# A change to a kernel

A Trainium2 kernel in raw Bass. Each change is traced through the code before it is run; then its result is given, and at the end why.

## The inputs

From the reference program:

~~~python
kernel_name = 'mk_dlrm_tower_d1_rec_r8_baf3f6'
~~~

The reference program's inputs, by name, type and shape:

~~~text
dense_ctx: float32 [512, 16]
ids: int32 [512, 39]
tbl_0: float32 [125000, 16]
tbl_1: float32 [1250, 16]
tbl_2: float32 [125000, 16]
tbl_3: float32 [125000, 16]
tbl_4: float32 [1000, 16]
tbl_5: float32 [1000, 16]
tbl_6: float32 [1000, 16]
tbl_7: float32 [12500, 16]
tbl_8: float32 [125000, 16]
tbl_9: float32 [125000, 16]
tbl_10: float32 [125000, 16]
tbl_11: float32 [1000, 16]
tbl_12: float32 [1250, 16]
tbl_13: float32 [12500, 16]
tbl_14: float32 [125000, 16]
tbl_15: float32 [125000, 16]
tbl_16: float32 [1000, 16]
tbl_17: float32 [1250, 16]
tbl_18: float32 [12500, 16]
tbl_19: float32 [1250, 16]
tbl_20: float32 [1250, 16]
tbl_21: float32 [1250, 16]
tbl_22: float32 [12500, 16]
tbl_23: float32 [125000, 16]
tbl_24: float32 [12500, 16]
tbl_25: float32 [12500, 16]
tbl_26: float32 [1000, 16]
tbl_27: float32 [1250, 16]
tbl_28: float32 [1000, 16]
tbl_29: float32 [12500, 16]
tbl_30: float32 [1000, 16]
tbl_31: float32 [1000, 16]
tbl_32: float32 [125000, 16]
tbl_33: float32 [125000, 16]
tbl_34: float32 [1000, 16]
tbl_35: float32 [1250, 16]
tbl_36: float32 [125000, 16]
tbl_37: float32 [12500, 16]
tbl_38: float32 [12500, 16]
W_top1: float32 [272, 512]
b_top1: float32 [512]
W_top2: float32 [512, 256]
b_top2: float32 [256]
W_top3: float32 [256, 1]
L0_rec_W0: float32 [128, 1521]
L0_rec_W1: float32 [128, 4992]
~~~

## The kernel

This version passes the check below.

~~~python
from contextlib import ExitStack
import numpy as np
import concourse.bass as bass
from concourse import mybir
F32 = mybir.dt.float32
F32R = mybir.dt.float32r
I32 = mybir.dt.int32
ALU = mybir.AluOpType
ACT = mybir.ActivationFunctionType
P = 128
B, F, D, H = 512, 39, 16, 128
M1, M2, DENSE = 512, 256, 16
TILES = B // P
CB = 512 // D
COLS = P // CB
NG, GB = 4, 8
GF = F + 1
CHUNKS = 6
LEFT = F * (F + 1) // 2 - CHUNKS * P
STEPS = 4
SLOTS = COLS * STEPS
SPLIT = 2 * F
PARTS = 3
PF = F // PARTS
LAST = STEPS - 1
LROWS = 96
def base_fields():
    extra = list(range(LEFT, LEFT + P - 3 * F))
    return [p % 32 for p in range(96)] + [32 + (p % 7) for p in range(21)] + extra
def pair_tables():
    base = base_fields()
    want = [CHUNKS * base.count(v) + (v < LEFT) for v in range(F)]
    out = [{v} | {(v + s) % F for s in range(1, F // 2 + 1)} for v in range(F)]
    while True:
        over = [v for v in range(F) if len(out[v]) > want[v]]
        if not over:
            break
        came, queue = {over[0]: None}, [over[0]]
        for v in queue:
            if len(out[v]) < want[v]:
                break
            for w in sorted(out[v]):
                if w not in came:
                    came[w] = v
                    queue.append(w)
        while came[v] is not None:
            out[came[v]].remove(v)
            out[v].add(came[v])
            v = came[v]
    left = {v: sorted(out[v] - {v})[0] for v in range(LEFT)}
    rest = {v: sorted(out[v] - ({left[v]} if v in left else set())) for v in range(F)}
    partner = [[rest[base[p]].pop(0) for p in range(P)] for _ in range(CHUNKS)]
    return partner, left
def t_uses(first):
    uses = [("base", 0)] + ([] if first else [("xT", -2)])
    for c in range(COLS):
        if c + 1 < COLS:
            uses.append(("base", c + 1))
        uses.append(("tr", c))
        if c + 1 < COLS and not (first and c == 0):
            uses.append(("xT", c - 1))
    return uses
T_FIRST, T_LATER, T_END = t_uses(True), t_uses(False), [("xT", -2), ("xT", -1)]
def count(tile, per_tile, k):
    return k if tile is None else tile * per_tile + (per_tile + k)
def t_count(tile, use):
    if tile is None:
        return T_FIRST.index(use) + 1
    uses = T_END if isinstance(tile, int) else T_LATER
    return tile * len(T_LATER) + (len(T_FIRST) + uses.index(use) + 1)
def build(nc, ids, dense_t, sel, ident, ones_col, w0a, w0b, w1, wt1, wt2, wt3, b1, b2, tables, out):
    ctx = ExitStack()
    with ctx:
        def sb(name, shape, dt=F32):
            return ctx.enter_context(nc.sbuf_tensor(name, shape, dt))
        def ps(name, shape):
            return ctx.enter_context(nc.psum_tensor(name, shape, F32))
        def sem(name):
            return ctx.enter_context(nc.semaphore(name))
        ids_sb = sb("ids_sb", [P, TILES * F], I32)
        idx = sb("idx", [P, F], I32)
        emb = sb("emb", [P, F * D])
        emb_split = sb("emb_split", [P, SPLIT, D])
        embT = sb("embT", [SPLIT, P, D], F32R)
        sel_r = sb("sel_r", [SPLIT, (CHUNKS + 2) * P], F32R)
        ident_sb = sb("ident_sb", [P, P])
        base_sb = sb("base_sb", [P, 2, 512])
        prod = sb("prod", [P, STEPS, 2, 512])
        prod_hi = sb("prod_hi", [P, STEPS, 2, 512], F32R)
        prod_lo = sb("prod_lo", [P, LAST, 2, 512], F32R)
        w0_hi = sb("w0_hi", [P, CHUNKS + 1, H], F32R)
        w0_lo = sb("w0_lo", [P, CHUNKS, H], F32R)
        w1_sb = sb("w1_sb", [P, F, H])
        x1_sb = sb("x1_sb", [P, 2, 512])
        x1T_hi = sb("x1T_hi", [P, NG, H], F32R)
        x1T_lo = sb("x1T_lo", [P, NG, H], F32R)
        e_rows = sb("e_rows", [P, NG, SPLIT])
        e_diag = [sb(f"e_diag{i}", [P, NG, 2, GB, GF], F32R) for i in range(2)]
        ones_sb = sb("ones_sb", [P, GB])
        gram_sb = sb("gram_sb", [P, GF, P])
        z1T = sb("z1T", [P, B])
        z2T = sb("z2T", [P, B])
        denseT = sb("denseT", [DENSE, B])
        wt1_sb = sb("wt1_sb", [P, 2, M1])
        wt1d_sb = sb("wt1d_sb", [DENSE, M1])
        wt2_sb = sb("wt2_sb", [P, M1 // P, M2])
        wt3_sb = sb("wt3_sb", [P, M2 // P])
        b1_sb = sb("b1_sb", [P, M1 // P])
        b2_sb = sb("b2_sb", [P, M2 // P])
        y_sb = sb("y_sb", [1, B])
        w0a_sb = prod[:, 0, :, :].rearrange("p a n -> p (a n)")[:, 0:(CHUNKS + 1) * H]
        w0b_sb = prod[:, 1, :, :].rearrange("p a n -> p (a n)")[:, 0:(CHUNKS + 1) * H]
        sel_sb = prod[0:SPLIT, 2, :, :].rearrange("p a n -> p (a n)")
        h1 = prod[:, 0:2, :, :].rearrange("p s a n -> p (s a) n")
        h2 = prod[:, 2, :, :]
        sel_ps = [ps(f"sel_ps{i}", [P, 2, 512]) for i in range(2)]
        x1_ps = ps("x1_ps", [P, 512])
        t_ps = ps("t_ps", [P, 512])
        gz_ps = [ps(f"gz_ps{i}", [P, 512]) for i in range(2)]
        z_ps = gz_ps[1]
        ids_in = sem("ids_in")
        consts_in = sem("consts_in")
        w1_in = sem("w1_in")
        tower_in = sem("tower_in")
        idx_ready = sem("idx_ready")
        look_up_begun = sem("look_up_begun")
        looked_up = [sem(f"looked_up{p}") for p in range(PARTS)]
        sel_ready = sem("sel_ready")
        w0_sum = sem("w0_sum")
        w0_hi_done = sem("w0_hi_done")
        w0_ready = sem("w0_ready")
        diag_zero = sem("diag_zero")
        diag_ready = sem("diag_ready")
        emb_hi_done = sem("emb_hi_done")
        emb_lo_done = sem("emb_lo_done")
        emb_turned = sem("emb_turned")
        embT_done = sem("embT_done")
        t_full = sem("t_full")
        xT_hi_done = sem("xT_hi_done")
        t_free = sem("t_free")
        sel_done = sem("sel_done")
        mult_done = sem("mult_done")
        hi_done = sem("hi_done")
        lo_done = sem("lo_done")
        main_done = sem("main_done")
        x1_taken = sem("x1_taken")
        diag_in = [sem(f"diag_in{i}") for i in range(2)]
        g_done = sem("g_done")
        g_taken = sem("g_taken")
        z_done = sem("z_done")
        z1_taken = sem("z1_taken")
        z2_taken = sem("z2_taken")
        h1_ps_done = sem("h1_ps_done")
        h1_done = sem("h1_done")
        h2_ps_done = sem("h2_ps_done")
        h2_done = sem("h2_done")
        y_ps_done = sem("y_ps_done")
        y_done = sem("y_done")
        y_out = sem("y_out")
        block = ctx.enter_context(nc.Block())
        @block.sync
        def _(sp):
            sp.dma_start(ids_sb[:, :].rearrange("p (t f) -> p t f", f=F),
                         ids.rearrange("(t p) f -> p t f", p=P)).then_inc(ids_in, 16)
            sp.dma_start(sel_sb, sel).then_inc(consts_in, 16)
            sp.dma_start(w0a_sb, w0a).then_inc(consts_in, 16)
            sp.dma_start(w0b_sb, w0b).then_inc(consts_in, 16)
            sp.dma_start(ident_sb[:, :], ident).then_inc(consts_in, 16)
            sp.dma_start(ones_sb[:, :], ones_col).then_inc(consts_in, 16)
            sp.dma_start(w1_sb[:, :, :], w1).then_inc(w1_in, 16)
            sp.dma_start(denseT[:, :], dense_t).then_inc(tower_in, 16)
            sp.dma_start(wt1_sb[:, :, :], wt1[0:2 * P, :].rearrange("(k p) n -> p k n", p=P)).then_inc(tower_in, 16)
            sp.dma_start(wt1d_sb[:, :], wt1[2 * P:2 * P + DENSE, :]).then_inc(tower_in, 16)
            sp.dma_start(wt2_sb[:, :, :], wt2.rearrange("(k p) n -> p k n", p=P)).then_inc(tower_in, 16)
            sp.dma_start(wt3_sb[:, :], wt3).then_inc(tower_in, 16)
            sp.dma_start(b1_sb[:, :], b1).then_inc(tower_in, 16)
            sp.dma_start(b2_sb[:, :], b2).then_inc(tower_in, 16)
            sp.wait_ge(diag_ready, 2)
            def diagonals(tile):
                for c in range(COLS):
                    sp.wait_ge(t_free, t_count(tile, ("tr", c)))
                    for g in range(GB):
                        rows = slice(g * D, (g + 1) * D)
                        sp.dma_start(e_diag[c % 2][rows, :, :, g, 0:F].bitcast(F32),
                                     e_rows[rows, :, :].rearrange("p n (s f) -> p n s f", s=2),
                                     ).then_inc(diag_in[c % 2], 16)
            diagonals(None)
            with sp.Fori(0, TILES - 1) as u:
                diagonals(u)
            sp.wait_ge(y_done, 1)
            sp.dma_start(out, y_sb[:, :]).then_inc(y_out, 16)
            sp.wait_ge(y_out, 16)
        @block.gpsimd
        def _(pool):
            pool.wait_ge(ids_in, 16)
            def look_up(tile):
                first = 0 if tile is None else (tile + 1) * F
                for p in range(PARTS):
                    if tile is not None:
                        pool.wait_ge(emb_lo_done, tile * PARTS + (p + 1))
                    nc.gpsimd.tensor_copy(idx[:, p * PF:(p + 1) * PF],
                                          ids_sb[:, bass.ds(first + p * PF, PF)]).then_inc(idx_ready, 1)
                    pool.wait_ge(idx_ready, count(tile, PARTS, p + 1))
                    pool.sem_inc(look_up_begun, 1)
                    for f in range(p * PF, (p + 1) * PF):
                        pool.indirect_dma_start(
                            emb[:, f * D:(f + 1) * D], None, tables[f],
                            bass.IndirectOffsetOnAxis(ap=idx[:, f:f + 1], axis=0),
                        ).then_inc(looked_up[p], 16)
            look_up(None)
            with pool.Fori(0, TILES - 1) as u:
                look_up(u)
        @block.tensor
        def _(pe):
            def selector(c):
                return sel_r[:, c * P:(c + 1) * P]
            def column(c):
                return embT[:, c * CB:(c + 1) * CB, :].rearrange("p b d -> p (b d)")
            def t_turn(tile, use):
                if tile is not None or use != T_FIRST[0]:
                    pe.wait_ge(t_free, t_count(tile, use) - 1)
            def transpose_emb(tile, q):
                if q == 0:
                    pe.wait_ge(emb_lo_done, count(tile, PARTS, PARTS))
                if tile is not None:
                    pe.wait_ge(mult_done, count(tile, SLOTS, q - 1))
                for k in range(8):
                    mm = nc.tensor.transpose(sel_ps[q][0:SPLIT, k // 4, (k % 4) * P:(k % 4 + 1) * P],
                                             emb_split[:, :, 8 * q + k], ident_sb[:, :])
                mm.then_inc(emb_turned, 1)
            def base_rows(tile, c):
                t_turn(tile, ("base", c))
                nc.tensor.matmul(t_ps[:, :], selector(0), column(c), start=True, stop=True).then_inc(t_full, 1)
            def emb_rows(tile, c):
                t_turn(tile, ("tr", c))
                for g in range(NG):
                    b0 = c * CB + g * GB
                    mm = nc.tensor.transpose(
                        t_ps[:, g * SPLIT:(g + 1) * SPLIT],
                        embT[:, b0:b0 + GB, :].rearrange("p b d -> p (b d)").bitcast(F32),
                        ident_sb[0:SPLIT, 0:SPLIT])
                mm.then_inc(t_full, 1)
            def transpose_x1(tile, c):
                t_turn(tile, ("xT", c))
                pe.wait_ge(x1_taken, count(tile, COLS, c + 1))
                for g in range(NG):
                    mm = nc.tensor.transpose(t_ps[:, g * P:(g + 1) * P], x1_sb[:, c % 2, g * P:(g + 1) * P],
                                             ident_sb[:, :])
                mm.then_inc(t_full, 1)
            def partners(tile, n):
                c, s = divmod(n, STEPS)
                if n >= 2:
                    pe.wait_ge(mult_done, count(tile, SLOTS, n - 1))
                if n == 0:
                    pe.wait_ge(embT_done, count(tile, 2, 2))
                    if tile is None:
                        pe.wait_ge(sel_ready, 1)
                if s < LAST:
                    for a in range(2):
                        mm = nc.tensor.matmul(sel_ps[s % 2][:, a, :], selector(1 + 2 * s + a), column(c),
                                              start=True, stop=True)
                else:
                    mm = nc.tensor.matmul(sel_ps[s % 2][0:LROWS, 0, :], selector(1 + CHUNKS)[:, 0:LROWS],
                                          column(c), start=True, stop=True)
                mm.then_inc(sel_done, 1)
            def main(tile, n):
                c, s = divmod(n, STEPS)
                if tile is None and n == 0:
                    pe.wait_ge(w0_ready, 1)
                if s == 0 and (tile is not None or c > 0):
                    pe.wait_ge(x1_taken, count(tile, COLS, c))
                pe.wait_ge(lo_done, count(tile, SLOTS, n + 1))
                if s < LAST:
                    for a in range(2):
                        k = 2 * s + a
                        hi, lo = prod_hi[:, s, a, :], prod_lo[:, s, a, :]
                        nc.tensor.matmul(x1_ps[:, :], w0_hi[:, k, :], hi, start=(k == 0), stop=False)
                        nc.tensor.matmul(x1_ps[:, :], w0_hi[:, k, :], lo, start=False, stop=False)
                        mm = nc.tensor.matmul(x1_ps[:, :], w0_lo[:, k, :], hi, start=False, stop=False)
                else:
                    mm = nc.tensor.matmul(x1_ps[:, :], w0_hi[0:LROWS, CHUNKS, :], prod_hi[0:LROWS, s, 0, :],
                                          start=False, stop=True)
                mm.then_inc(main_done, 1)
            def gram(tile, c, g):
                if g == 0:
                    pe.wait_ge(t_free, t_count(tile, ("xT", c)))
                    if c < 0:
                        pe.wait_ge(diag_in[c % 2], tile * (2 * 16 * GB) + 2 * 16 * GB)
                    else:
                        pe.wait_ge(diag_in[c % 2], count(tile, 2 * 16 * GB, 16 * GB * (c // 2 + 1)))
                if tile is not None or c > 0 or g > 1:
                    pe.wait_ge(g_taken, count(tile, SLOTS, NG * c + g - 1))
                if tile is not None and (c, g) == (0, 1):
                    pe.wait_ge(z2_taken, tile + 1)
                o = gz_ps[g % 2][:, 0:GB * GF]
                e_hi = e_diag[c % 2][:, g, 0, :, :].rearrange("p b f -> p (b f)")
                e_lo = e_diag[c % 2][:, g, 1, :, :].rearrange("p b f -> p (b f)")
                nc.tensor.matmul(o, x1T_hi[:, g, :], e_hi, start=True, stop=False)
                nc.tensor.matmul(o, x1T_hi[:, g, :], e_lo, start=False, stop=False)
                nc.tensor.matmul(o, x1T_lo[:, g, :], e_hi, start=False, stop=True).then_inc(g_done, 1)
            def layer2(tile, j0, j1):
                if j0 == 0:
                    pe.wait_ge(g_taken, count(tile, SLOTS, 0))
                for j in range(j0, j1):
                    mm = nc.tensor.matmul(z_ps[:, 0:P], w1_sb[:, j, :], gram_sb[:, j, :],
                                          start=(j == 0), stop=(j == F - 1))
                if j1 == F:
                    mm.then_inc(z_done, 1)
            def grams(tile, c, g):
                if tile is not None or c >= 0:
                    gram(tile, c, g)
                    gram(tile, c, g + 1)
            def do_tile(tile):
                later = tile is not None
                transpose_emb(tile, 0)
                if later:
                    main(tile, -2)
                transpose_emb(tile, 1)
                if later:
                    main(tile, -1)
                partners(tile, 0)
                base_rows(tile, 0)
                partners(tile, 1)
                if later:
                    transpose_x1(tile, -2)
                partners(tile, 2)
                for n in range(SLOTS - 2):
                    c, s = divmod(n, STEPS)
                    main(tile, n)
                    if n + 3 < SLOTS:
                        partners(tile, n + 3)
                    if s == 0:
                        if c + 1 < COLS:
                            base_rows(tile, c + 1)
                        grams(tile, *((c - 2, 0) if c != 1 else (-1, 2)))
                    if s == 1:
                        if c != 1:
                            grams(tile, c - 2, 2)
                        emb_rows(tile, c)
                    if s == 2 and (later or c > 0):
                        transpose_x1(tile, c - 1)
                    if n == 3:
                        grams(tile, -1, 0)
                    if later and n in (5, 6, 7):
                        layer2(tile, (n - 5) * F // 3, (n - 4) * F // 3)
            pe.wait_ge(consts_in, 80)
            do_tile(None)
            pe.wait_ge(w1_in, 16)
            with pe.Fori(0, TILES - 1) as u:
                do_tile(u)
            end = TILES - 1
            main(end, -2)
            transpose_x1(end, -2)
            main(end, -1)
            grams(end, -2, 0)
            grams(end, -2, 2)
            transpose_x1(end, -1)
            grams(end, -1, 0)
            grams(end, -1, 2)
            layer2(end, 0, F)
            pe.wait_ge(tower_in, 7 * 16)
            pe.wait_ge(z1_taken, TILES)
            pe.wait_ge(z2_taken, TILES)
            for m in range(M1 // P):
                o = sel_ps[m // 2][:, m % 2, :]
                cols = slice(m * P, (m + 1) * P)
                nc.tensor.matmul(o, wt1_sb[:, 0, cols], z1T[:, :], start=True, stop=False)
                nc.tensor.matmul(o, wt1_sb[:, 1, cols], z2T[:, :], start=False, stop=False)
                nc.tensor.matmul(o, wt1d_sb[:, cols], denseT[:, :], start=False, stop=True).then_inc(h1_ps_done, 1)
            for m in range(M2 // P):
                o = [x1_ps, gz_ps[0]][m]
                for k in range(M1 // P):
                    pe.wait_ge(h1_done, k + 1)
                    mm = nc.tensor.matmul(o[:, :], wt2_sb[:, k, m * P:(m + 1) * P], h1[:, k, :],
                                          start=(k == 0), stop=(k == M1 // P - 1))
                mm.then_inc(h2_ps_done, 1)
            for k in range(M2 // P):
                pe.wait_ge(h2_done, k + 1)
                mm = nc.tensor.matmul(t_ps[0:1, :], wt3_sb[:, k:k + 1], h2[:, k, :],
                                      start=(k == 0), stop=(k == M2 // P - 1))
            mm.then_inc(y_ps_done, 1)
        @block.scalar
        def _(act):
            def copy(o, i):
                return nc.scalar.activation(o, i, ACT.Copy)
            def split_emb(tile):
                for p in range(PARTS):
                    act.wait_ge(looked_up[p], count(tile, 16 * PF, 16 * PF))
                    fields = slice(p * PF, (p + 1) * PF)
                    copy(emb_split[:, fields, :].bitcast(F32R),
                         emb[:, p * PF * D:(p + 1) * PF * D].rearrange("p (f d) -> p f d", d=D),
                         ).then_inc(emb_hi_done, 1)
            def take_embT(tile, q):
                act.wait_ge(emb_turned, count(tile, 2, q + 1))
                copy(embT[:, :, 8 * q:8 * q + 8].rearrange("p b d -> p d b"),
                     sel_ps[q][0:SPLIT, :, :].rearrange("p a (d b) -> p (a d) b", d=4)).then_inc(embT_done, 1)
            def take_base(tile, c):
                act.wait_ge(t_full, t_count(tile, ("base", c)))
                if tile is not None or c >= 2:
                    act.wait_ge(mult_done, count(tile, SLOTS, STEPS * (c - 1)))
                copy(base_sb[:, c % 2, :], t_ps[:, :]).then_inc(t_free, 1)
            def take_emb_rows(tile, c):
                if c < 0:
                    act.wait_ge(t_full, t_count(tile, uses_of(tile)[0]) - 1)
                else:
                    act.wait_ge(t_full, t_count(tile, ("tr", c)))
                if tile is not None or c > 0:
                    if c == -1:
                        act.wait_ge(diag_in[0], tile * (2 * 16 * GB) + 2 * 16 * GB)
                    elif c % 2:
                        act.wait_ge(diag_in[0], count(tile, 2 * 16 * GB, 16 * GB * (c // 2 + 1)))
                    else:
                        act.wait_ge(diag_in[1], count(tile, 2 * 16 * GB, 16 * GB * (c // 2)))
                copy(e_rows[:, :, :].rearrange("p n f -> p (n f)"), t_ps[:, 0:NG * SPLIT]).then_inc(t_free, 1)
            def uses_of(tile):
                return T_END if isinstance(tile, int) else T_LATER
            def take_x1T(tile, c):
                act.wait_ge(t_full, t_count(tile, ("xT", c)))
                copy(x1T_hi[:, :, :].rearrange("p n h -> p (n h)"), t_ps[:, :]).then_inc(xT_hi_done, 1)
            def products_hi(tile, n):
                s = n % STEPS
                act.wait_ge(mult_done, count(tile, SLOTS, n + 1))
                if tile is not None or n >= STEPS:
                    act.wait_ge(main_done, count(tile, SLOTS, n - STEPS + 1))
                if s < LAST:
                    copy(prod_hi[:, s, :, :], prod[:, s, :, :]).then_inc(hi_done, 1)
                else:
                    copy(prod_hi[0:LROWS, s, 0, :], prod[0:LROWS, s, 0, :]).then_inc(hi_done, 1)
            def take_x1(tile, c):
                act.wait_ge(main_done, count(tile, SLOTS, STEPS * (c + 1)))
                copy(x1_sb[:, c % 2, :], x1_ps[:, :]).then_inc(x1_taken, 1)
            def take_gram(tile, c, g):
                act.wait_ge(g_done, count(tile, SLOTS, NG * c + g + 1))
                if tile is not None and c == 0 and g == 0:
                    act.wait_ge(z_done, tile + 1)
                    act.wait_ge(z1_taken, tile + 1)
                b0 = (c % COLS) * CB + g * GB
                copy(gram_sb[:, :, b0:b0 + GB].rearrange("p j b -> p b j"),
                     gz_ps[g % 2][:, 0:GB * GF].rearrange("p (b j) -> p b j", b=GB)).then_inc(g_taken, 1)
            def take_grams(tile, c, g):
                if tile is not None or c >= 0:
                    take_gram(tile, c, g)
                    take_gram(tile, c, g + 1)
            def do_tile(tile):
                later = tile is not None
                split_emb(tile)
                if later:
                    take_grams(tile, -3, 2)
                    take_emb_rows(tile, -1)
                    products_hi(tile, -1)
                take_embT(tile, 0)
                take_embT(tile, 1)
                if later:
                    take_x1(tile, -1)
                take_base(tile, 0)
                products_hi(tile, 0)
                if later:
                    take_x1T(tile, -2)
                for n in range(SLOTS - 2):
                    c, s = divmod(n, STEPS)
                    products_hi(tile, n + 1)
                    if n == 4:
                        take_grams(tile, -1, 0)
                    if s == 1:
                        if c + 1 < COLS:
                            take_base(tile, c + 1)
                        take_grams(tile, *((c - 2, 0) if c != 1 else (-1, 2)))
                    if s == 2:
                        if c != 1:
                            take_grams(tile, c - 2, 2)
                        take_emb_rows(tile, c)
                    if s == 3:
                        if later or c > 0:
                            take_x1T(tile, c - 1)
                        take_x1(tile, c)
            act.wait_ge(w0_sum, 1)
            copy(w0_hi[:, :, :].rearrange("p k h -> p (k h)"), w0a_sb).then_inc(w0_hi_done, 1)
            do_tile(None)
            with act.Fori(0, TILES - 1) as u:
                do_tile(u)
            end = TILES - 1
            take_grams(end, -3, 2)
            take_emb_rows(end, -1)
            products_hi(end, -1)
            take_x1T(end, -2)
            take_x1(end, -1)
            take_grams(end, -2, 0)
            take_grams(end, -2, 2)
            take_x1T(end, -1)
            take_grams(end, -1, 0)
            take_grams(end, -1, 2)
            act.wait_ge(tower_in, 7 * 16)
            for m in range(M1 // P):
                act.wait_ge(h1_ps_done, m + 1)
                nc.scalar.activation(h1[:, m, :], sel_ps[m // 2][:, m % 2, :], ACT.Relu,
                                     bias=b1_sb[:, m:m + 1]).then_inc(h1_done, 1)
            for m in range(M2 // P):
                act.wait_ge(h2_ps_done, m + 1)
                nc.scalar.activation(h2[:, m, :], [x1_ps, gz_ps[0]][m][:, :], ACT.Relu,
                                     bias=b2_sb[:, m:m + 1]).then_inc(h2_done, 1)
            act.wait_ge(y_ps_done, 1)
            copy(y_sb[:, :], t_ps[0:1, :]).then_inc(y_done, 1)
        @block.vector
        def _(dve):
            def subtract(o, whole, hi):
                return nc.vector.tensor_tensor(o, whole, hi, ALU.subtract)
            def split_emb(tile):
                for p in range(PARTS):
                    dve.wait_ge(emb_hi_done, count(tile, PARTS, p + 1))
                    subtract(emb_split[:, F + p * PF:F + (p + 1) * PF, :],
                             emb[:, p * PF * D:(p + 1) * PF * D].rearrange("p (f d) -> p f d", d=D),
                             emb_split[:, p * PF:(p + 1) * PF, :]).then_inc(emb_lo_done, 1)
            def multiply(tile, n):
                c, s = divmod(n, STEPS)
                dve.wait_ge(sel_done, count(tile, SLOTS, n + 1))
                if s == 0:
                    dve.wait_ge(t_free, t_count(tile, ("base", c)))
                if tile is not None or n >= STEPS:
                    dve.wait_ge(hi_done, count(tile, SLOTS, n - STEPS + 1))
                if s < LAST:
                    base = base_sb[:, c % 2, :].unsqueeze(1).to_broadcast([P, 2, 512])
                    nc.vector.tensor_tensor(prod[:, s, :, :], sel_ps[s % 2][:, :, :], base,
                                            ALU.mult).then_inc(mult_done, 1)
                else:
                    nc.vector.tensor_tensor(prod[0:LROWS, s, 0, :], sel_ps[s % 2][0:LROWS, 0, :],
                                            base_sb[0:LROWS, c % 2, :], ALU.mult).then_inc(mult_done, 1)
            def products_lo(tile, n):
                s = n % STEPS
                dve.wait_ge(hi_done, count(tile, SLOTS, n + 1))
                if tile is not None or n >= STEPS:
                    dve.wait_ge(main_done, count(tile, SLOTS, n - STEPS + 1))
                if s < LAST:
                    subtract(prod_lo[:, s, :, :], prod[:, s, :, :],
                             prod_hi[:, s, :, :].bitcast(F32)).then_inc(lo_done, 1)
                else:
                    subtract(prod_hi[32:64, s, 0, :], prod[32:64, s, 0, :],
                             prod_hi[32:64, s, 0, :].bitcast(F32)).then_inc(lo_done, 1)
            def take_x1T(tile, c):
                dve.wait_ge(xT_hi_done, count(tile, COLS, c + 1))
                subtract(x1T_lo[:, :, :].rearrange("p n h -> p (n h)"), t_ps[:, :],
                         x1T_hi[:, :, :].rearrange("p n h -> p (n h)").bitcast(F32)).then_inc(t_free, 1)
            def take_z(tile):
                dve.wait_ge(g_taken, count(tile, SLOTS, 0))
                nc.vector.tensor_copy(z1T[:, bass.ds(tile * P, P)], gram_sb[:, F, :]).then_inc(z1_taken, 1)
                dve.wait_ge(z_done, tile + 1)
                nc.vector.tensor_copy(z2T[:, bass.ds(tile * P, P)], z_ps[:, 0:P]).then_inc(z2_taken, 1)
            def do_tile(tile):
                later = tile is not None
                split_emb(tile)
                if later:
                    products_lo(tile, -1)
                multiply(tile, 0)
                multiply(tile, 1)
                products_lo(tile, 0)
                if later:
                    take_x1T(tile, -2)
                for n in range(SLOTS - 2):
                    c, s = divmod(n, STEPS)
                    multiply(tile, n + 2)
                    products_lo(tile, n + 1)
                    if s == 3 and (later or c > 0):
                        take_x1T(tile, c - 1)
                    if n == 7 and later:
                        take_z(tile)
            for i in range(2):
                nc.vector.memset(e_diag[i][:, :, :, :, :].bitcast(F32), 0.0).then_inc(diag_zero, 1)
            dve.wait_ge(consts_in, 80)
            nc.vector.tensor_copy(sel_r[:, :], sel_sb).then_inc(sel_ready, 1)
            nc.vector.tensor_tensor(w0a_sb, w0a_sb, w0b_sb, ALU.add).then_inc(w0_sum, 1)
            dve.wait_ge(diag_zero, 2)
            for i in range(2):
                for g in range(NG):
                    last = nc.vector.tensor_copy(e_diag[i][:, g, 0, :, F], ones_sb[:, :])
                last.then_inc(diag_ready, 1)
            dve.wait_ge(w0_hi_done, 1)
            n = CHUNKS * H
            subtract(w0_lo[:, :, :].rearrange("p k h -> p (k h)"), w0a_sb[:, 0:n],
                     w0_hi[:, 0:CHUNKS, :].rearrange("p k h -> p (k h)").bitcast(F32))
            subtract(w0_hi[64:96, CHUNKS, :], w0a_sb[64:96, n:n + H],
                     w0_hi[64:96, CHUNKS, :].bitcast(F32)).then_inc(w0_ready, 1)
            do_tile(None)
            with dve.Fori(0, TILES - 1) as u:
                do_tile(u)
            end = TILES - 1
            products_lo(end, -1)
            take_x1T(end, -2)
            take_x1T(end, -1)
            take_z(end)
def kernel(**inputs):
    import concourse.bacc as bacc
    from concourse.bass_utils import run_bass_kernel_spmd
    partner, left = pair_tables()
    base = base_fields()
    sel = np.zeros((SPLIT, CHUNKS + 2, P), np.float32)
    rows = np.arange(P)
    left_rows = [(r + v, v, w) for r in (0, 32, 64) for v, w in left.items()]
    for s in range(2):
        sel[s * F + np.array(base), 0, rows] = 1
        for c in range(CHUNKS):
            sel[s * F + np.array(partner[c]), 1 + c, rows] = 1
        for p, _, w in left_rows:
            sel[s * F + w, 1 + CHUNKS, p] = 1
    w0 = np.asarray(inputs["L0_rec_W0"])
    w0a = np.zeros((P, CHUNKS + 1, H), w0.dtype)
    w0b = np.zeros((P, CHUNKS + 1, H), w0.dtype)
    for p, c, i, j in ([(p, c, base[p], partner[c][p]) for c in range(CHUNKS) for p in range(P)]
                       + [(p, CHUNKS, i, j) for p, i, j in left_rows]):
        w0a[p, c] = w0[:, i * F + j]
        if i != j:
            w0b[p, c] = w0[:, j * F + i]
    w1 = np.asarray(inputs["L0_rec_W1"]).reshape(H, H, F).transpose(1, 2, 0)
    arrays = {
        "ids": np.asarray(inputs["ids"]),
        "dense_t": np.asarray(inputs["dense_ctx"]).T,
        "sel": sel.reshape(SPLIT, -1),
        "ident": np.eye(P, dtype=np.float32),
        "ones_col": (np.arange(P)[:, None] // D == np.arange(GB)[None, :]).astype(np.float32),
        "w0a": w0a.reshape(P, -1),
        "w0b": w0b.reshape(P, -1),
        "w1": w1,
        "wt1": np.asarray(inputs["W_top1"]),
        "wt2": np.asarray(inputs["W_top2"]),
        "wt3": np.asarray(inputs["W_top3"]).reshape(M2 // P, P).T,
        "b1": np.asarray(inputs["b_top1"]).reshape(M1 // P, P).T,
        "b2": np.asarray(inputs["b_top2"]).reshape(M2 // P, P).T,
    }
    for f in range(F):
        arrays[f"tbl_{f}"] = np.asarray(inputs[f"tbl_{f}"])
    arrays = {n: np.ascontiguousarray(a) for n, a in arrays.items()}
    nc = bacc.Bacc("TRN2", target_bir_lowering=False, num_devices=1)
    aps = {n: nc.dram_tensor(f"{n}_dram", a.shape, mybir.dt.from_np(a.dtype), kind="ExternalInput").ap()
           for n, a in arrays.items()}
    out = nc.dram_tensor("y_dram", (1, B), F32, kind="ExternalOutput").ap()
    tables = [aps.pop(f"tbl_{f}") for f in range(F)]
    build(nc, tables=tables, out=out, **aps)
    r = run_bass_kernel_spmd(nc, [{f"{n}_dram": a for n, a in arrays.items()}], core_ids=[0])
    return r.results[0]["y_dram"].reshape(B, 1)
~~~

## The check

Each version is built for the chip and then run in the instruction-level simulator with its race detector on. The run must end, and the outputs must be finite and agree with the reference within bounds. A version can fail by a data race, a semaphore race, a deadlock, NaN or inf, wrong values, a read of memory that it has not written, or a refusal by the build. The simulator fills memory that was never written with NaN and refuses most reads of bytes that still belong to an earlier tile. The race detector takes semaphore waits and drains, with what follows from them, as order. Queue order serves between TensorE's matmuls and transposes, except in the row-tile case below; on another engine it does not order a compute instruction's write after an earlier compute instruction's read, whatever the distance. It also counts as data races, when nothing orders them, two engines on one PSUM bank and 32-partition quadrant, reads included; two matmuls from different row tiles of one tiling mode into one bank and quadrant; and two Pool instructions in which different Q7 cores both read or both write the same 16 partitions, the cores being counted from each operand's start partition. A wait on an engine's compute instruction covers its earlier compute instructions. Most reads of SBUF or PSUM bytes last written under another tensor's name are refused, padding included.

## Change 1, to the kernel above

~~~diff
--- before.py
+++ after.py
@@ -52,20 +52,24 @@
     partner = [[rest[base[p]].pop(0) for p in range(P)] for _ in range(CHUNKS)]
     return partner, left
 def t_uses(first):
-    uses = [("base", 0)] + ([] if first else [("xT", -2)])
-    for c in range(COLS):
-        if c + 1 < COLS:
-            uses.append(("base", c + 1))
-        uses.append(("tr", c))
-        if c + 1 < COLS and not (first and c == 0):
+    uses = [("emb", 0), ("base", 0)] if first else [("xT", -3), ("tr", -1), ("emb", 0), ("base", 0), ("xT", -2)]
+    for c in range(COLS - 1):
+        uses += [("base", c + 1), ("tr", c)]
+        if c < COLS - 2 and not (first and c == 0):
             uses.append(("xT", c - 1))
     return uses
-T_FIRST, T_LATER, T_END = t_uses(True), t_uses(False), [("xT", -2), ("xT", -1)]
+T_FIRST, T_LATER = t_uses(True), t_uses(False)
+T_END = [("xT", -3), ("tr", -1), ("xT", -2), ("xT", -1)]
+BEGIN = -5
+def steps(tile):
+    return range(BEGIN if tile is not None else 0, 0 if isinstance(tile, int) else SLOTS + BEGIN)
 def count(tile, per_tile, k):
     return k if tile is None else tile * per_tile + (per_tile + k)
 def t_count(tile, use):
     if tile is None:
         return T_FIRST.index(use) + 1
+    if use == ("tr", -2):
+        return tile * len(T_LATER) + len(T_FIRST)
     uses = T_END if isinstance(tile, int) else T_LATER
     return tile * len(T_LATER) + (len(T_FIRST) + uses.index(use) + 1)
 def build(nc, ids, dense_t, sel, ident, ones_col, w0a, w0b, w1, wt1, wt2, wt3, b1, b2, tables, out):
@@ -95,7 +99,7 @@
         x1T_hi = sb("x1T_hi", [P, NG, H], F32R)
         x1T_lo = sb("x1T_lo", [P, NG, H], F32R)
         e_rows = sb("e_rows", [P, NG, SPLIT])
-        e_diag = [sb(f"e_diag{i}", [P, NG, 2, GB, GF], F32R) for i in range(2)]
+        e_diag = [sb(f"e_diag{i}", [P, NG, 2, GB, GF], F32R) for i in range(COLS)]
         ones_sb = sb("ones_sb", [P, GB])
         gram_sb = sb("gram_sb", [P, GF, P])
         z1T = sb("z1T", [P, B])
@@ -118,6 +122,8 @@
         t_ps = ps("t_ps", [P, 512])
         gz_ps = [ps(f"gz_ps{i}", [P, 512]) for i in range(2)]
         z_ps = gz_ps[1]
+        def emb_ps(q):
+            return [gz_ps[0], gz_ps[1], t_ps, gz_ps[0]][q]
         ids_in = sem("ids_in")
         consts_in = sem("consts_in")
         w1_in = sem("w1_in")
@@ -144,7 +150,7 @@
         lo_done = sem("lo_done")
         main_done = sem("main_done")
         x1_taken = sem("x1_taken")
-        diag_in = [sem(f"diag_in{i}") for i in range(2)]
+        diag_in = [sem(f"diag_in{i}") for i in range(COLS)]
         g_done = sem("g_done")
         g_taken = sem("g_taken")
         z_done = sem("z_done")
@@ -175,18 +181,19 @@
             sp.dma_start(wt3_sb[:, :], wt3).then_inc(tower_in, 16)
             sp.dma_start(b1_sb[:, :], b1).then_inc(tower_in, 16)
             sp.dma_start(b2_sb[:, :], b2).then_inc(tower_in, 16)
-            sp.wait_ge(diag_ready, 2)
+            sp.wait_ge(diag_ready, COLS)
             def diagonals(tile):
-                for c in range(COLS):
+                for c in range(0 if tile is None else -1, 0 if isinstance(tile, int) else COLS - 1):
                     sp.wait_ge(t_free, t_count(tile, ("tr", c)))
                     for g in range(GB):
                         rows = slice(g * D, (g + 1) * D)
-                        sp.dma_start(e_diag[c % 2][rows, :, :, g, 0:F].bitcast(F32),
+                        sp.dma_start(e_diag[c % COLS][rows, :, :, g, 0:F].bitcast(F32),
                                      e_rows[rows, :, :].rearrange("p n (s f) -> p n s f", s=2),
-                                     ).then_inc(diag_in[c % 2], 16)
+                                     ).then_inc(diag_in[c % COLS], 16)
             diagonals(None)
             with sp.Fori(0, TILES - 1) as u:
                 diagonals(u)
+            diagonals(TILES - 1)
             sp.wait_ge(y_done, 1)
             sp.dma_start(out, y_sb[:, :]).then_inc(y_out, 16)
             sp.wait_ge(y_out, 16)
@@ -214,30 +221,38 @@
         def _(pe):
             def selector(c):
                 return sel_r[:, c * P:(c + 1) * P]
+            def samples(b0, n):
+                return embT[:, b0:b0 + n, :].rearrange("p b d -> p (b d)")
             def column(c):
-                return embT[:, c * CB:(c + 1) * CB, :].rearrange("p b d -> p (b d)")
+                return samples(c % COLS * CB, CB)
             def t_turn(tile, use):
                 if tile is not None or use != T_FIRST[0]:
                     pe.wait_ge(t_free, t_count(tile, use) - 1)
             def transpose_emb(tile, q):
                 if q == 0:
                     pe.wait_ge(emb_lo_done, count(tile, PARTS, PARTS))
-                if tile is not None:
-                    pe.wait_ge(mult_done, count(tile, SLOTS, q - 1))
-                for k in range(8):
-                    mm = nc.tensor.transpose(sel_ps[q][0:SPLIT, k // 4, (k % 4) * P:(k % 4 + 1) * P],
-                                             emb_split[:, :, 8 * q + k], ident_sb[:, :])
-                mm.then_inc(emb_turned, 1)
+                    if tile is not None:
+                        pe.wait_ge(g_taken, count(tile, SLOTS, -3 * NG))
+                if q == 2:
+                    t_turn(tile, ("emb", 0))
+                if q == 3:
+                    pe.wait_ge(embT_done, count(tile, 3, 1))
+                for k in range(4):
+                    mm = nc.tensor.transpose(emb_ps(q)[0:SPLIT, k * P:(k + 1) * P],
+                                             emb_split[:, :, 4 * q + k], ident_sb[:, :])
+                mm.then_inc(t_full if q == 2 else emb_turned, 1)
             def base_rows(tile, c):
                 t_turn(tile, ("base", c))
+                if tile is None and c == 0:
+                    pe.wait_ge(embT_done, 3)
                 nc.tensor.matmul(t_ps[:, :], selector(0), column(c), start=True, stop=True).then_inc(t_full, 1)
             def emb_rows(tile, c):
                 t_turn(tile, ("tr", c))
                 for g in range(NG):
-                    b0 = c * CB + g * GB
+                    b0 = (c % COLS) * CB + g * GB
                     mm = nc.tensor.transpose(
                         t_ps[:, g * SPLIT:(g + 1) * SPLIT],
-                        embT[:, b0:b0 + GB, :].rearrange("p b d -> p (b d)").bitcast(F32),
+                        samples(b0, GB).bitcast(F32),
                         ident_sb[0:SPLIT, 0:SPLIT])
                 mm.then_inc(t_full, 1)
             def transpose_x1(tile, c):
@@ -249,10 +264,11 @@
                 mm.then_inc(t_full, 1)
             def partners(tile, n):
                 c, s = divmod(n, STEPS)
-                if n >= 2:
+                if tile is not None or n >= 2:
                     pe.wait_ge(mult_done, count(tile, SLOTS, n - 1))
                 if n == 0:
-                    pe.wait_ge(embT_done, count(tile, 2, 2))
+                    pe.wait_ge(t_free, t_count(tile, ("emb", 0)))
+                    pe.wait_ge(embT_done, count(tile, 3, 3))
                     if tile is None:
                         pe.wait_ge(sel_ready, 1)
                 if s < LAST:
@@ -284,17 +300,14 @@
             def gram(tile, c, g):
                 if g == 0:
                     pe.wait_ge(t_free, t_count(tile, ("xT", c)))
-                    if c < 0:
-                        pe.wait_ge(diag_in[c % 2], tile * (2 * 16 * GB) + 2 * 16 * GB)
-                    else:
-                        pe.wait_ge(diag_in[c % 2], count(tile, 2 * 16 * GB, 16 * GB * (c // 2 + 1)))
+                    pe.wait_ge(diag_in[c % COLS], count(tile, 16 * GB, 0 if c < 0 else 16 * GB))
                 if tile is not None or c > 0 or g > 1:
                     pe.wait_ge(g_taken, count(tile, SLOTS, NG * c + g - 1))
                 if tile is not None and (c, g) == (0, 1):
                     pe.wait_ge(z2_taken, tile + 1)
                 o = gz_ps[g % 2][:, 0:GB * GF]
-                e_hi = e_diag[c % 2][:, g, 0, :, :].rearrange("p b f -> p (b f)")
-                e_lo = e_diag[c % 2][:, g, 1, :, :].rearrange("p b f -> p (b f)")
+                e_hi = e_diag[c % COLS][:, g, 0, :, :].rearrange("p b f -> p (b f)")
+                e_lo = e_diag[c % COLS][:, g, 1, :, :].rearrange("p b f -> p (b f)")
                 nc.tensor.matmul(o, x1T_hi[:, g, :], e_hi, start=True, stop=False)
                 nc.tensor.matmul(o, x1T_hi[:, g, :], e_lo, start=False, stop=False)
                 nc.tensor.matmul(o, x1T_lo[:, g, :], e_hi, start=False, stop=True).then_inc(g_done, 1)
@@ -311,47 +324,44 @@
                     gram(tile, c, g)
                     gram(tile, c, g + 1)
             def do_tile(tile):
-                later = tile is not None
-                transpose_emb(tile, 0)
-                if later:
-                    main(tile, -2)
-                transpose_emb(tile, 1)
-                if later:
-                    main(tile, -1)
-                partners(tile, 0)
-                base_rows(tile, 0)
-                partners(tile, 1)
-                if later:
-                    transpose_x1(tile, -2)
-                partners(tile, 2)
-                for n in range(SLOTS - 2):
+                first, last = tile is None, isinstance(tile, int)
+                if first:
+                    for q in range(4):
+                        transpose_emb(tile, q)
+                    base_rows(tile, 0)
+                    for n in range(3):
+                        partners(tile, n)
+                for n in steps(tile):
                     c, s = divmod(n, STEPS)
                     main(tile, n)
-                    if n + 3 < SLOTS:
+                    if n + 3 < 0 or not last:
                         partners(tile, n + 3)
-                    if s == 0:
-                        if c + 1 < COLS:
-                            base_rows(tile, c + 1)
-                        grams(tile, *((c - 2, 0) if c != 1 else (-1, 2)))
-                    if s == 1:
-                        if c != 1:
-                            grams(tile, c - 2, 2)
+                    if n == -4:
+                        emb_rows(tile, -1)
+                    if n == -4 and not last:
+                        for q in range(4):
+                            transpose_emb(tile, q)
+                    if s == 0 and c >= 0:
+                        base_rows(tile, c + 1)
+                    if n == -3 and not last:
+                        base_rows(tile, 0)
+                    if (s == 1 and c != 1) or n == 4:
+                        grams(tile, c - 2, 0)
+                    if (s == 2 and c != 1) or n == 5:
+                        grams(tile, c - 2, 2)
+                    if s == 2 and c >= 0:
                         emb_rows(tile, c)
-                    if s == 2 and (later or c > 0):
+                    if s == 3 and not (first and c == 0):
                         transpose_x1(tile, c - 1)
-                    if n == 3:
-                        grams(tile, -1, 0)
-                    if later and n in (5, 6, 7):
-                        layer2(tile, (n - 5) * F // 3, (n - 4) * F // 3)
+                    if n in (6, 7, 8) and not first:
+                        layer2(tile, (n - 6) * F // 3, (n - 5) * F // 3)
             pe.wait_ge(consts_in, 80)
             do_tile(None)
             pe.wait_ge(w1_in, 16)
             with pe.Fori(0, TILES - 1) as u:
                 do_tile(u)
             end = TILES - 1
-            main(end, -2)
-            transpose_x1(end, -2)
-            main(end, -1)
+            do_tile(end)
             grams(end, -2, 0)
             grams(end, -2, 2)
             transpose_x1(end, -1)
@@ -391,29 +401,23 @@
                          emb[:, p * PF * D:(p + 1) * PF * D].rearrange("p (f d) -> p f d", d=D),
                          ).then_inc(emb_hi_done, 1)
             def take_embT(tile, q):
-                act.wait_ge(emb_turned, count(tile, 2, q + 1))
-                copy(embT[:, :, 8 * q:8 * q + 8].rearrange("p b d -> p d b"),
-                     sel_ps[q][0:SPLIT, :, :].rearrange("p a (d b) -> p (a d) b", d=4)).then_inc(embT_done, 1)
+                if q == 2:
+                    act.wait_ge(t_full, t_count(tile, ("emb", 0)))
+                else:
+                    act.wait_ge(emb_turned, count(tile, 3, min(q + 1, 3)))
+                done = copy(embT[:, :, 4 * q:4 * q + 4].rearrange("p b d -> p d b"),
+                            emb_ps(q)[0:SPLIT, :].rearrange("p (d b) -> p d b", d=4))
+                done.then_inc(t_free if q == 2 else embT_done, 1)
             def take_base(tile, c):
                 act.wait_ge(t_full, t_count(tile, ("base", c)))
                 if tile is not None or c >= 2:
                     act.wait_ge(mult_done, count(tile, SLOTS, STEPS * (c - 1)))
                 copy(base_sb[:, c % 2, :], t_ps[:, :]).then_inc(t_free, 1)
             def take_emb_rows(tile, c):
-                if c < 0:
-                    act.wait_ge(t_full, t_count(tile, uses_of(tile)[0]) - 1)
-                else:
-                    act.wait_ge(t_full, t_count(tile, ("tr", c)))
+                act.wait_ge(t_full, t_count(tile, ("tr", c)))
                 if tile is not None or c > 0:
-                    if c == -1:
-                        act.wait_ge(diag_in[0], tile * (2 * 16 * GB) + 2 * 16 * GB)
-                    elif c % 2:
-                        act.wait_ge(diag_in[0], count(tile, 2 * 16 * GB, 16 * GB * (c // 2 + 1)))
-                    else:
-                        act.wait_ge(diag_in[1], count(tile, 2 * 16 * GB, 16 * GB * (c // 2)))
+                    act.wait_ge(diag_in[(c - 1) % COLS], count(tile, 16 * GB, 0 if c <= 0 else 16 * GB))
                 copy(e_rows[:, :, :].rearrange("p n f -> p (n f)"), t_ps[:, 0:NG * SPLIT]).then_inc(t_free, 1)
-            def uses_of(tile):
-                return T_END if isinstance(tile, int) else T_LATER
             def take_x1T(tile, c):
                 act.wait_ge(t_full, t_count(tile, ("xT", c)))
                 copy(x1T_hi[:, :, :].rearrange("p n h -> p (n h)"), t_ps[:, :]).then_inc(xT_hi_done, 1)
@@ -442,48 +446,48 @@
                     take_gram(tile, c, g)
                     take_gram(tile, c, g + 1)
             def do_tile(tile):
-                later = tile is not None
-                split_emb(tile)
-                if later:
-                    take_grams(tile, -3, 2)
-                    take_emb_rows(tile, -1)
-                    products_hi(tile, -1)
-                take_embT(tile, 0)
-                take_embT(tile, 1)
-                if later:
-                    take_x1(tile, -1)
-                take_base(tile, 0)
-                products_hi(tile, 0)
-                if later:
-                    take_x1T(tile, -2)
-                for n in range(SLOTS - 2):
+                first, last = tile is None, isinstance(tile, int)
+                if first:
+                    split_emb(tile)
+                    for q in range(4):
+                        take_embT(tile, q)
+                    take_base(tile, 0)
+                    products_hi(tile, 0)
+                for n in steps(tile):
                     c, s = divmod(n, STEPS)
-                    products_hi(tile, n + 1)
-                    if n == 4:
-                        take_grams(tile, -1, 0)
-                    if s == 1:
-                        if c + 1 < COLS:
-                            take_base(tile, c + 1)
-                        take_grams(tile, *((c - 2, 0) if c != 1 else (-1, 2)))
-                    if s == 2:
+                    if n + 1 < 0 or not last:
+                        products_hi(tile, n + 1)
+                    if n == BEGIN and not last:
+                        split_emb(tile)
+                    if s == 0 and not (first and c <= 1):
+                        take_x1T(tile, c - 2)
+                    if n == -4:
+                        take_emb_rows(tile, -1)
+                    if n == -4 and not last:
+                        for q in range(4):
+                            take_embT(tile, q)
+                    if s == 1 and c >= 0:
+                        take_base(tile, c + 1)
+                    if n == -3 and not last:
+                        take_base(tile, 0)
+                    if (s == 2 and c != 1) or n == 5:
+                        take_grams(tile, c - 2, 0)
+                    if s == 3:
+                        if c != -1:
+                            take_emb_rows(tile, c)
                         if c != 1:
                             take_grams(tile, c - 2, 2)
-                        take_emb_rows(tile, c)
-                    if s == 3:
-                        if later or c > 0:
-                            take_x1T(tile, c - 1)
                         take_x1(tile, c)
+                    if n == 6:
+                        take_grams(tile, c - 2, 2)
             act.wait_ge(w0_sum, 1)
             copy(w0_hi[:, :, :].rearrange("p k h -> p (k h)"), w0a_sb).then_inc(w0_hi_done, 1)
             do_tile(None)
             with act.Fori(0, TILES - 1) as u:
                 do_tile(u)
             end = TILES - 1
-            take_grams(end, -3, 2)
-            take_emb_rows(end, -1)
-            products_hi(end, -1)
+            do_tile(end)
             take_x1T(end, -2)
-            take_x1(end, -1)
             take_grams(end, -2, 0)
             take_grams(end, -2, 2)
             take_x1T(end, -1)
@@ -545,30 +549,31 @@
                 dve.wait_ge(z_done, tile + 1)
                 nc.vector.tensor_copy(z2T[:, bass.ds(tile * P, P)], z_ps[:, 0:P]).then_inc(z2_taken, 1)
             def do_tile(tile):
-                later = tile is not None
-                split_emb(tile)
-                if later:
-                    products_lo(tile, -1)
-                multiply(tile, 0)
-                multiply(tile, 1)
-                products_lo(tile, 0)
-                if later:
-                    take_x1T(tile, -2)
-                for n in range(SLOTS - 2):
+                first, last = tile is None, isinstance(tile, int)
+                if first:
+                    split_emb(tile)
+                    multiply(tile, 0)
+                    multiply(tile, 1)
+                    products_lo(tile, 0)
+                for n in steps(tile):
                     c, s = divmod(n, STEPS)
-                    multiply(tile, n + 2)
-                    products_lo(tile, n + 1)
-                    if s == 3 and (later or c > 0):
-                        take_x1T(tile, c - 1)
-                    if n == 7 and later:
+                    if n + 2 < 0 or not last:
+                        multiply(tile, n + 2)
+                    if n + 1 < 0 or not last:
+                        products_lo(tile, n + 1)
+                    if n == BEGIN and not last:
+                        split_emb(tile)
+                    if s == 0 and not (first and c <= 1):
+                        take_x1T(tile, c - 2)
+                    if n == 8 and not first:
                         take_z(tile)
-            for i in range(2):
+            for i in range(COLS):
                 nc.vector.memset(e_diag[i][:, :, :, :, :].bitcast(F32), 0.0).then_inc(diag_zero, 1)
             dve.wait_ge(consts_in, 80)
             nc.vector.tensor_copy(sel_r[:, :], sel_sb).then_inc(sel_ready, 1)
             nc.vector.tensor_tensor(w0a_sb, w0a_sb, w0b_sb, ALU.add).then_inc(w0_sum, 1)
-            dve.wait_ge(diag_zero, 2)
-            for i in range(2):
+            dve.wait_ge(diag_zero, COLS)
+            for i in range(COLS):
                 for g in range(NG):
                     last = nc.vector.tensor_copy(e_diag[i][:, g, 0, :, F], ones_sb[:, :])
                 last.then_inc(diag_ready, 1)
@@ -582,7 +587,7 @@
             with dve.Fori(0, TILES - 1) as u:
                 do_tile(u)
             end = TILES - 1
-            products_lo(end, -1)
+            do_tile(end)
             take_x1T(end, -2)
             take_x1T(end, -1)
             take_z(end)
~~~

### Trace

1. Hunks in order.
   - `t_uses`, `T_END`, `BEGIN`, `steps`, `t_count`: the schedule of `t_ps` uses. The "emb" use is new, and the loop now runs from slot -5 to 10.
   - `e_diag` and `diag_in`: 2 to 4 each.
   - `emb_ps`: embedding transposes move from `sel_ps` to `gz_ps[0]`, `gz_ps[1]`, `t_ps`, `gz_ps[0]`.
   - SP `diagonals`: columns -1..2 per later tile, plus a tail call.
   - PE `samples`, `column`, `transpose_emb`, `base_rows`, `emb_rows`, `partners`, `gram`, `do_tile`, tail.
   - ACT `take_embT`, `take_emb_rows`, `do_tile`, tail.
   - DVE `do_tile`, four memsets, `diag_zero`, tail.

2. Space. One `e_diag` is 4·2·8·40·4 = 10240 B per partition, so growth is 20480 B. All tensors together come to about 186 KB of roughly 208 KiB. PSUM stays at 4+1+1+2 = 8 banks. It fits.

3. Does PE issue `t_ps` uses in list order? `T_FIRST` is emb, base0, base1, tr0, base2, tr1, xT0, base3, tr2 (9).
   - First tile: q2, `base_rows` 0, n=0 base1, n=2 tr0, n=4 base2, n=6 tr1, n=7 xT0, n=8 base3, n=10 tr2. Equal.
   - Later: n=-5 is divmod (-2,3), giving xT-3; n=-4 tr-1 then emb; n=-3 base0; n=-1 xT-2; n=0 base1; n=2 tr0; n=3 xT-1; n=4 base2; n=6 tr1; n=7 xT0; n=8 base3; n=10 tr2. That is the 13 of `T_LATER`.
   - End: xT-3, tr-1, xT-2, then the tail's xT-1, as `T_END`.

4. Do the consumers follow it? ACT takes tr2 in the next trip at n=-5, `take_emb_rows(tile, -2)`, with count 13·tile+9: 9, 22, 35, and 48 at the end. These are the totals after each tile. Then xT-3 and tr-1, emb at n=-4, base0 at -3, xT-2 at 0, base1 at 1, tr0 at 3, xT-1 at 4, base2 at 5, tr1 at 7, xT0 at 8, base3 at 9. DVE frees xT at n=-4, 0, 4, 8. Each use gives one `t_free` increment, and PE's `t_turn` serialises them even though ACT and DVE both increment.

5. Are slots covered once? PE main: 0..10, then -5..10, and -5..-1 at the end. Partners: 0..13 first, then -2..13; at the end only -2, -1. ACT hi: 0..11, then -4..11, then -4..-1. DVE multiply: 0..12, then -3..12, then -3..-1; lo: 0..11, then -4..11, then -4..-1. No gap or duplicate.

6. Embedding banks. `gz_ps` was last used by column 0's grams. q0 waits `count(tile, SLOTS, -3 * NG)` = 4, 20, 36: all four are evacuated. The layer-2 result in `gz_ps[1]` was read before, since gram (0,1) waits on `z2_taken`. q3 reuses `gz_ps[0]` after `embT_done` ≥ 3·tile+4, which is q0's copy. Three copies per tile raise `embT_done` and q2's raises `t_free`; `emb_turned` values 1, 2, 3 match q0, q1, q3. Could grams (-3,0) overwrite q1 or q3 before ACT reads them? At n=-3 `partners(tile, 0)` comes first and waits on all three `embT_done` and on emb's `t_free`. That closes it.

7. `embT` reuse. ACT overwrites it at n=-4 while old column 3 might still be read. PE issues `partners(tile, -1)` and `emb_rows(tile, -1)` before the transposes, so ACT's wait on `emb_turned` covers those reads. `emb_split` is rewritten at n=-5 only after ACT's previous `take_embT` waits covered its transposes.

8. First-tile `base_rows` now precedes `partners(0)`, which held the `sel_ready` wait. Is `sel_r` unordered there? DVE copies `sel_r` before `split_emb`; PE's q0 waits for `emb_lo_done` 3, and a wait on an engine's compute instruction covers its earlier compute instructions. The added `embT_done` 3 and `t_turn` cover all four `embT` copies. The same chain through `sel_done` keeps `multiply(0)` after the w0 subtract's read of `prod`.

9. `e_diag` counts. Each semaphore takes 8·16 = 128 per round. Gram with c<0 waits 128·tile+128; c≥0 waits 128·tile+256, or 128 first. Index 3 gets its first round at `diagonals(0)`, c=-1, and gram -1 in trip 0 waits 128. At the end, 512 = four rounds. Reuse: column 0's grams run at n=9, 10 and its refill follows tr0 at n=2 of the next trip; column 1: grams -3,-2, refill after n=6; column 2: 1, 2 against 10; column 3: 4, 5 against the next -4. Each refill waits on a `t_free` that follows a later PE transpose.

10. `e_rows` reuse. c=-2 waits `diag_in[1]` and c=-1 waits `diag_in[2]`, both 128·tile+128; c=0 waits `diag_in[3]` at the same count; c=1 waits `diag_in[0]` at 128·tile+256. Each names the DMAs just before. The DMA page of the Trainium skill says completions need the full count; these are full eight-DMA counts and no next round on that semaphore can be in flight.

11. Deadlock at the seam. n=-5: `main(-5)` needs lo 11 from DVE's previous n=10; xT-3 needs tr2 taken, which ACT reaches after `split_emb`, whose gathers depend only on an old `emb_lo_done`. ACT's `take_grams(-4, 2)` has PE's n=10 grams; `take_x1(-2)` needs `main(-5)`, already first. n=-4: `main(-4)` needs `x1_taken` of column 2, done by ACT at -5; tr-1 needs DVE's `take_x1T(-3)`, whose hi copy is earlier at ACT n=-4; q2 needs `take_emb_rows(-1)`, which precedes `take_embT`. n=-3: partners 0 needs slot 14 multiplied, DVE n=-4. n=-2: gram (-3,2) needs ACT's n=-2 take. No wait points forward.

12. Middle and tail. At n=6 layer 2 waits for ACT n=6's last take; DVE's n=8 frees xT0 before `take_z`, so base3 and the last layer-2 part proceed. Gram (0,0)'s take at n=10 waits on z. In the tail ACT and DVE take xT-2, ACT takes the grams, PE issues xT-1: orders agree.

13. `x1T` and `x1_sb`. xT-2 at n=-1 follows grams -3 at n=-3, -2; xT-1 at 3 follows 1, 2; xT0 at 7 follows 4, 5; xT-3 follows 9, 10. `take_x1(c)` waits on a main issued after xT(c-2). The DVE `prod` rewrite waits on `sel_done` of partners(m), behind `main(m-3)` and so behind lo(m-4).

14. Weighing. No fault found. The riskiest new access is the transposes in `gz_ps`; `g_taken` before q0, and the waits in `partners(tile, 0)` before the next gram, close it. The arithmetic and bank contents are unchanged, so values should hold. The forecast is a pass.

Verdict before the run: it passes the check (chance of passing: 90 in 100).

### Result

The version passed the check.

## Why change 1 passed

A near version deadlocked:

~~~text
DeadlockException: Deadlock detected!
simulate(): machine quiescent with 7 timeline(s) still parked — deadlock:
  Core 0: ACT waits for PE, PE waits for ACT.
  The program has branches, so an instruction said to be still to come may never run.
  Core 0: ACT is stuck at I-1384 (Activation, kernel.py:393): t_full (Sem119) is 9 and must be >= 10. PE I-665 (Matmult, kernel.py:260) would add 1, but comes 4 instructions after I-2013, where PE is stuck; 16 more instructions would add to it.
[cut]
~~~

From that version to this one:

~~~diff
--- before.py
+++ after.py
@@ -69,4 +69,6 @@
     if tile is None:
         return T_FIRST.index(use) + 1
+    if use == ("tr", -2):
+        return tile * len(T_LATER) + len(T_FIRST)
     uses = T_END if isinstance(tile, int) else T_LATER
     return tile * len(T_LATER) + (len(T_FIRST) + uses.index(use) + 1)
@@ -472,5 +474,5 @@
                         take_grams(tile, c - 2, 0)
                     if s == 3:
-                        if c >= 0:
+                        if c != -1:
                             take_emb_rows(tile, c)
                         if c != 1:
~~~

The fragile place is the seam between tiles. PE's loop ends at slot 10, where `emb_rows(tile, c)` with c = 2 puts ("tr", 2) in `t_ps`. ACT drains such a use only at s == 3, and slot 11 is now -5 of the next trip, where `divmod` gives c = -2.

`if c != -1:` lets ACT take it there. `if use == ("tr", -2):` gives its count, 13·tile + 9: 9, 22, 35 and, at the end, 48. Only c = -1 is skipped, because slot -4 has taken that column.

The near version had `if c >= 0:`, so nobody took column 2. `T_FIRST` has 9 uses and only 8 would be freed. `transpose_x1(tile, -3)` in slot -5 waits for `t_free` 9, so PE likely stops there. ACT passes on to `take_x1T(tile, -3)`, which waits for `t_full` 10. The message prints exactly that: "t_full (Sem119) is 9 and must be >= 10", with the PE increment 4 instructions after where PE is stuck. That PE's wait is on `t_free` is likely, as the message does not name it.

The rule comes from the code: each `t_ps` use must be freed once, in list order, before PE's next.

The trace in hindsight. The forecast was right. Step 4 decided it: it counted the tr2 take at slot -5 as 9, 22, 35 and 48, the drain the near version lacks; step 11 placed it before xT-3. Step 14 is false in "bank contents are unchanged": `emb_ps` puts the embedding transposes in `gz_ps[0]`, `gz_ps[1]` and `t_ps` instead of `sel_ps`, as step 1 says. Step 11's "depend only on an old `emb_lo_done`" leaves out Pool's own `idx_ready` wait, which closes on Pool itself. The other counts hold on recount. The pass settles, in the simulator, the seam order and the `e_diag` rounds, and that the tensors fit; the sum of about 186 KB is a count from the code. No run on a chip is shown.

To carry over. When a loop is shifted so that a tile's last slots run in the next trip, list the uses of each shared buffer in issue order and check that each has a taker with a count at the seam, negative columns and the last tile included.
